# A change to a kernel

A Trainium2 kernel in raw Bass. Each change is traced through the code before it is run; then its result is given, and at the end why.

## The kernel

This version passes the check below. Parts that the changes do not touch are left out, as marked.

~~~python
from contextlib import ExitStack
import numpy as np
import concourse.bass as bass
from concourse import mybir
F32 = mybir.dt.float32
I32 = mybir.dt.int32
U32 = mybir.dt.uint32
U8 = mybir.dt.uint8
ALU = mybir.AluOpType
ACT = mybir.ActivationFunctionType
AX = mybir.AxisListType
P = 128
J = 28
G = 7
QUAD = 4
ENDS, LATE = (4, 3), 3
FD = 64
# ... lines 18 to 27 left out
def at(i, per, k):
    return i * per + k
def hold(e, sem, value, passed):
    e.wait_ge(sem, value)
    e.sem_inc(passed, 1)
def rows_of(i, b, size):
    return bass.ds(i * (2 * size) + b * size, size)
def bcast(ap, axis, n):
    a = ap.unsqueeze(axis)
    shape = list(a.shape)
    shape[axis] = n
    return a.to_broadcast(shape)
class Program:
    def __init__(self, nc, ins, out, n_nodes, real_pp, ctx):
        self.nc, self.ins, self.out, self.ctx = nc, ins, out, ctx
        self.n_nodes = n_nodes
        self.edges_pp = ins["src"].shape[1]
        self.real_pp, self.spare = real_pp, self.edges_pp - real_pp
        self.nodes_pp = ins["x"].shape[0] // P
        self.n_edges = P * self.edges_pp
        self.n_rows = P * self.nodes_pp
        self.chunks = self.edges_pp // J
# ... lines 50 to 54 left out
        self.gather_width = (2 * FD, FD, FD, P)
        def dram(name, shape, dt=F32):
            return nc.dram_tensor(name, shape, dt).ap()
        n, e = self.n_rows, self.n_edges
        self.qv_table = dram("qv_table", [n, 2 * FD])
        self.k_table = dram("k_table", [n, FD])
        self.k_edges = dram("k_edges", [e, FD])
        self.row_at = dram("row_at", [self.chunks // 2, 2 * 2 * P], U32)
        self.er_table = dram("er_table", [n, 2])
        self.er_edges = dram("er_edges", [e, 2])
        self.end_table = dram("end_table", [n, 1])
        self.x_tables = [dram(f"x_table{k}", [n, FD]) for k in (1, 2)]
        self.hidden_table = dram("hidden_table", [n, P])
        self.shape = [(4, 16), (2, 64), (1, 64), (0, 128)]
        self.width = [h * (d + 2) if h else d for h, d in self.shape]
        self.sums = [dram(f"sums{k}", [e, w]) for k, w in enumerate(self.width)]
        def keep(name, shape, dt=F32):
            return ctx.enter_context(nc.sbuf_tensor(name, shape, dt))
        self.x = keep("x_now", [P, self.nodes_pp, FD])
        self.aux = keep("aux_now", [P, self.nodes_pp, FD])
        self.same = keep("same", [P, self.edges_pp])
        self.pen = keep("pen", [P, self.edges_pp])
# ... lines 77 to 83 stand in the diff
        self.x_share = keep("x_share", [P, self.nodes_pp])
        self.mean_share = keep("mean_share", [P, self.nodes_pp])
        self.bias_share = keep("bias_share", [P, self.nodes_pp])
        self.skip_gate = keep("skip_gate", [P, self.nodes_pp])
        self.msg_bias = keep("msg_bias", [P, FD])
        self.eps = keep("eps", [P, 2])
        self.ident = keep("ident", [P, P])
        self.ones = keep("ones", [P, P])
        self.chain = keep("chain", [P, P])
        self.chain_t = keep("chain_t", [P, P])
        self.chain_pen = keep("chain_pen", [P, P])
        self.first = keep("first_dst", [P, 1])
        self.first_index = keep("first_index", [P, 1], U32)
        self.fix_from = keep("fix_from", [P, 1], U32)
        self.fix_to = keep("fix_to", [P, 1], U32)
        self.param = {}
        for name in BC:
            self.param[name] = keep("bc_" + name, [P, int(np.prod(ins[name].shape))])
        self.gate_bias = keep("gate_bias", [P, 1])
        self.slope = keep("prelu_slope", [P, 1])
        self.w_nodes = keep("w_nodes", [P, 2, 4 * FD])
        self.gate_a = keep("gate_a", [P, FD])
# ... lines 106 to 131 left out
def in_turn(groups, *stages, per=1):
    for step in range(per * (groups - 1) + max(lag for lag, _ in stages) + 1):
        for lag, stage in reversed(stages):
            g, off = divmod(step - lag, per)
            if off == 0 and 0 <= g < groups:
                stage(g)
def setup_phase(p, sems):
    nc, ins = p.nc, p.ins
    Q, T = p.find_rows // P, p.nodes_pp
    with ExitStack() as ctx:
        sb = lambda n, s, d=F32: ctx.enter_context(nc.sbuf_tensor(n, s, d))
        sem = lambda n: sems.enter_context(nc.semaphore(n))
# ... lines 144 to 187 left out
        def _(e):
# ... lines 189 to 197 left out
            e.iota(p.lim_i[:, :], pattern=[[0, 1]], base=p.edges_pp, channel_multiplier=p.edges_pp)
            e.iota(p.node_i[:, :], pattern=[[1, T]], base=0, channel_multiplier=T).then_inc(before_in, 1)
        @block.vector
        def _(e):
# ... lines 202 to 217 left out
            e.tensor_reduce(holder[:, :], reached[:, :, :], AX.X, ALU.add)
# ... lines 219 to 247 left out
def search_phase(p, sems):
    nc, ins = p.nc, p.ins
# ... lines 250 to 254 left out
    with ExitStack() as ctx:
        sb = lambda n, s, d=F32: ctx.enter_context(nc.sbuf_tensor(n, s, d))
        sem = lambda n: sems.enter_context(nc.semaphore(n))
        dst_f = sb("dst_f", [P, p.edges_pp + 1])
# ... lines 259 to 282 left out
        xt_ps = ctx.enter_context(nc.psum_tensor("xt_ps", [P, 2, QUAD, P], F32))
        proj_ps = ctx.enter_context(nc.psum_tensor("proj_ps", [P, QUAD, 2, 4 * FD], F32))
        to_pe, from_pe = sem("setup_to_pe"), sem("setup_from_pe")
        s_got = [sem(f"s_got{g}") for g in range(groups)]
        s_end, s_endst, s_last, s_shifted = sem("s_end"), sem("s_endst"), sem("s_last"), sem("s_shifted")
        s_index, s_fix = sem("s_index"), sem("s_fix")
        s_xps, s_xt = sem("s_xps"), sem("s_xt")
        s_proj, s_taken = sem("s_proj"), sem("s_taken")
        s_outst = [sem(f"s_outst{u}") for u in range(outs)]
        stored = lambda u: 32 * len(batches[u::outs])
        aside = sb("aside_numbers", [p.chunks // 2, 2 * P], U32)
        aside_f = sb("aside_f", [p.chunks // 2, 2, 2 * P])
        aside_at = sb("aside_at", [p.chunks // 2, 2, 2 * P], U32)
        s_aside, s_at, s_atst = sem("s_aside"), sem("s_at"), sem("s_atst")
        er_cleared, s_counted = sem("er_cleared"), sem("s_counted")
        s_quartered = sem("s_quartered")
        block = ctx.enter_context(nc.Block(no_gpsimd_drain=True))
        @block.sync
        def _(e):
            def late(to, of):
                e.dma_start(to, of).then_inc(p.late, 16)
                p.lates += 16
# ... lines 305 to 311 stand in the diff
            load(e, p.w1[:, :], ins["L1_gnn_W"])
            for h in range(2):
                load(e, p.w1_heads[h * FD:(h + 1) * FD, :], ins["L1_gnn_W"][:, h * FD:(h + 1) * FD])
            with nc.allow_non_contiguous_dma(reason="four short columns"):
                for k, name in enumerate("lr"):
                    load(e, p.att_cols[:, 2 * k:2 * k + 2], ins[f"L1_gnn_attn_{name}"].rearrange("h d -> d h"))
            for c in range(24, p.chunks):
                clear_chunk(p, e, c)
            column = lambda name: ins[name].unsqueeze(1)
            for k in range(2):
                for n in range(2):
                    late(p.w3_x[n * FD:(n + 1) * FD, n * P + k * FD:n * P + (k + 1) * FD],
                         ins["L3_gnn_msg_w1"][k, 0:FD, :])
                late(p.w3_msg[k * FD:(k + 1) * FD, :], ins["L3_gnn_msg_w2"][k, :, :])
            late(p.w3_um[:, :], ins["L3_gnn_upd_w1"][FD:P, :])
            late(p.w2_mk[:, 0:FD], ins["L2_gnn_W_msg"])
            late(p.w2_mk[:, FD:P], ins["L2_gnn_W_k"])
            with nc.allow_non_contiguous_dma(reason="short columns"):
                for n in range(2):
                    s = slice(n * FD, (n + 1) * FD)
                    late(p.w2_qr[s, s], ins["L2_gnn_W_q"][0:FD, :])
                    late(p.w2_qe[s, s], ins["L2_gnn_W_q"][FD:P, :])
# ... lines 334 to 337 left out
                    late(p.bn_affine[s, 0:1], column("L1_gnn_bn_gamma"))
                    late(p.bn_affine[s, 1:2], column("L1_gnn_bn_beta"))
            for k in range(2):
                e.dma_start(p.er_edges.rearrange("(p j) f -> p (j f)", p=P)[:, k * p.edges_pp:(k + 1) * p.edges_pp],
                            p.zeros[:, 0:p.edges_pp]).then_inc(er_cleared, 16)
            e.wait_ge(s_end, 1)
            e.dma_start(p.end_table.rearrange("(p t) a -> p (t a)", p=P), ends[:, :]).then_inc(s_endst, 16)
            e.wait_ge(s_at, 1)
            e.dma_start(p.row_at, aside_at.rearrange("r n f -> r (n f)")).then_inc(s_atst, 16)
            e.wait_ge(er_cleared, 32)
            e.wait_ge(p.late, p.lates)
            e.wait_ge(s_atst, 16)
        @block.gpsimd
        def _(e):
            for t in range(T):
                if t % G == 0:
                    after(e, s_counted, t // G - ring + 1)
                e.indirect_dma_start(picked[:, t % (ring * G), :], None, ins["dst_table"],
                                     bass.IndirectOffsetOnAxis(ap=p.row_u[:, t:t + 1], axis=0))\
                    .then_inc(s_got[t // G], 16)
            for u in range(outs):
                e.wait_ge(s_outst[u], stored(u))
# ... lines 360 to 366 stand in the diff
            for t in [*range(1, T), 0]:
                if t == 1:
                    e.wait_ge(s_index, 1)
                    e.wait_ge(p.k_cleared, 16 * p.chunks)
                if t == half:
                    e.wait_ge(s_endst, 16)
                    e.indirect_dma_start(fix_f[:, :], None, p.end_table,
                                         bass.IndirectOffsetOnAxis(ap=p.first_index[:, 0:1], axis=0))\
                        .then_inc(s_fix, 16)
                    e.wait_ge(s_index, 2)
                if t == 0:
                    e.wait_ge(s_index, 3)
                e.indirect_dma_start(p.k_edges, bass.IndirectOffsetOnAxis(ap=p.start_ix[:, t:t + 1], axis=0),
                                     k_all[:, t, :], None, bounds_check=p.n_edges - 1,
                                     oob_is_err=False).then_inc(p.k_sent, 16)
        @block.vector
        def _(e):
            e.memset(dst_f[:, 0:1], -1.0)
            e.wait_ge(p.dst_in, 16)
            e.tensor_copy(dst_f[:, 1:], p.dst_i[:, :])
            e.tensor_copy(p.node[:, :], p.node_i[:, :])
            e.tensor_copy(node_ps[:, :], p.node_i[:, :])
# ... lines 389 to 395 left out
            def ends_of(g):
# ... lines 397 to 401 left out
                e.tensor_reduce(count[:, now], compared[:, :, :], AX.X, ALU.add)
# ... lines 403 to 489 left out
            e.tensor_tensor(p.same[:, :], dst_f[:, 1:], dst_f[:, 0:p.edges_pp], ALU.is_equal)
# ... lines 491 to 515 left out
            for g in range(0, T, 2 * G):
# ... lines 517 to 519 left out
                e.tensor_reduce(p.skip_gate[:, g:g + 2 * G], gated, AX.X, ALU.add)
                e.drain()
            e.tensor_copy(fix_lim[:, :], p.lim_i[:, :])
            e.tensor_reduce(chained[:, :], p.chain[:, :], AX.X, ALU.max)
# ... lines 524 to 588 left out
                o, rows = b % outs, slice(8 * b, 8 * b + 2 * len(batches[b]))
                e.wait_ge(s_taken, min(2 * b + 2, len(units)))
                e.dma_start(p.qv_table.rearrange("(p t) f -> p t f", p=P)[:, rows, :],
                            qv_out[o][:, 0:2 * len(batches[b]), :]).then_inc(s_outst[o], 16)
                e.dma_start(p.k_table.rearrange("(p t) f -> p t f", p=P)[:, rows, :], k_all[:, rows, :])\
                    .then_inc(s_outst[o], 16)
            in_turn(len(batches), (0, move), (2, store))
            for u in range(outs):
                e.wait_ge(s_outst[u], stored(u))
class EdgePhase:
    def __init__(self, p, layer, ctx, gather_from, gather_into, parts=1, gathered=None, merged=False):
        nc = p.nc
        self.p, self.k = p, layer
        self.heads, self.depth = p.shape[layer]
        self.width = p.width[layer]
        self.rounds = p.chunks // 2
        self.gather_from, self.gather_into = gather_from, gather_into
        tag = f"edge{layer}"
        self.sb = lambda n, s, d=F32: ctx.enter_context(nc.sbuf_tensor(f"{tag}_{n}", s, d))
        self.ps = lambda n, s: ctx.enter_context(nc.psum_tensor(f"{tag}_{n}", s, F32))
        self.sem = lambda n: ctx.enter_context(nc.semaphore(f"{tag}_{n}"))
        h = self.heads
# ... lines 611 to 618 stand in the diff
        self.gathered = gathered if self.begun else \
            [[self.sem(f"gathered{b}_{c}") for c in range(parts)] for b in (0, 1)]
        self.alone = 2 if self.begun else 0
        self.rows_free = [self.sem(f"rows_free{b}") for b in (0, 1)]
        self.attr_free = [self.sem(f"attr_free{b}") for b in (0, 1)]
        self.ready = [self.sem(f"ready{b}") for b in (0, 1)]
        self.stored = [self.sem(f"stored{b}") for b in (0, 1)]
        self.val_free = [self.sem(f"val_free{b}") for b in (0, 1)]
        self.summed = self.sem("summed")
        self.part_summed, self.tail_ready = self.sem("part_summed"), self.sem("tail_ready")
        self.cut, self.end = 0, J
        self.passed = self.sem("passed")
        self.opening = self.alone + 1
        self.sync_helps = layer in SYNC_HELPS
        self.scalar_step = 1 if layer in SCALAR_HELPS else 2 if layer in SCALAR_HELPS_SECOND else 0
        self.taken_off = 16 * (self.sync_helps + (self.scalar_step > 0))
        wide = p.gather_width[layer]
        self.flat_from = gather_from.rearrange("n f -> (n f)").rearrange("(o n) -> o n", o=1).bitcast(U8)
        self.row_bytes = BYTES * wide
        self.first_at = 2 * P * (1 if wide == P else 0)
        assert p.gather_width[layer] in (FD, P) and gather_from.shape[1] == wide
        if self.sync_helps:
            self.sync_rows = self.sb("sync_rows", [P, wide])
            self.sync_in, self.placed, self.last_in = self.sem("sync_in"), self.sem("placed"), self.sem("last_in")
            self.at_sync, self.at_sync_in = self.sb("at_sync", [1, P], U32), self.sem("at_sync_in")
        if self.scalar_step:
            self.scalar_rows_now = self.sb("scalar_rows", [P, wide])
            self.scalar_in, self.laid, self.other_in = self.sem("scalar_in"), self.sem("laid"), self.sem("other_in")
            self.at_scalar, self.at_scalar_in = self.sb("at_scalar", [1, P], U32), self.sem("at_scalar_in")
# ... lines 648 to 650 left out
        if h:
            by_head = lambda a: a.rearrange("p (h j) -> p h j", h=h)
            self.peak = [self.sb(f"peak{b}", [P, h, J + 1]) for b in (0, 1)]
            self.weight_arg = self.sb("weight_arg", [P, h, J])
            self.decay_arg = self.sb("decay_arg", [P, h, J])
            self.merged = merged
            if self.merged:
                self.pens = by_head(self.sb("pens", [P, h * (J + 1)])[:, :])
                self.scores = by_head(self.in_bank(h * (J + 1)))
                self.pen_now, self.score = self.pens[:, :, 1:], self.scores[:, :, 1:]
                self.pen_of = lambda now: bcast(p.pen[:, now], 1, h)
                self.lag = by_head(self.in_bank(h * J))
            else:
                self.pen_now = self.in_bank(J)
                self.pen_of = lambda now: p.pen[:, now]
                self.score = by_head(self.in_bank(h * J))
                self.lag = by_head(self.in_bank(h * J))
            self.weight = by_head(self.in_bank(h * J))
            self.to_exp, self.weighed, self.decayed = self.sem("to_exp"), self.sem("weighed"), self.sem("decayed")
    def in_bank(self, n):
        at_ = self.taken_of_bank
        self.taken_of_bank += n
        assert self.taken_of_bank <= 512
        return self.bank[:, at_:at_ + n]
# ... lines 675 to 682 stand in the diff
        def store(b, now):
            e.dma_start(out[:, now, :], self.sums[b][:, :, :]).then_inc(self.stored[b], 16)
        for b in (0, 1):
            e.sem_inc(self.stored[b], 1)
            load(b, b)
        def turn(i, helped=False, helps_next=False, others=None):
# ... lines 689 to 701 stand in the diff
                    if b == 0:
                        if helped:
                            hold(e, self.placed, at(i, 16, 16), self.passed)
                        hold(e, self.at_sync_in, at(i - (self.opening - 1), 16, 16), self.passed)
                    self.fetch(e, slice(b * P // 2, (b + 1) * P // 2), self.at_sync, self.sync_rows, self.sync_in)
                hold(e, self.ready[b], at(i, 1, 1), self.passed)
                store(b, rows_of(i, b, J))
        if self.sync_helps:
            self.load_numbers(e, self.opening, 0, self.at_sync, self.at_sync_in)
            for i in range(self.opening):
                turn(i, False, i == self.opening - 1, 16 * (i + 1) if self.scalar_step else None)
            if self.scalar_step == 2:
                pairs = (self.rounds - 1 - self.opening) // 2
                assert self.opening + 2 * pairs == self.rounds - 1
                with e.Fori(0, pairs - 1) as k:
                    turn(k * 2 + self.opening, True, True, at(k, 16, 16 * (self.opening + 1)))
                    turn(k * 2 + (self.opening + 1), True, True)
                turn(self.rounds - 3, True, True, 16 * (self.opening + pairs))
                turn(self.rounds - 2, True, False)
            else:
                with e.Fori(self.opening, self.rounds - 2) as i:
# ... lines 723 to 739 left out
    def by_sync(self, i):
        return self.sync_helps and i in range(self.opening, self.rounds - 1)
# ... lines 742 to 744 left out
    def fetch(self, e, rows, numbers, to, landed):
        for first in range(rows.start, rows.stop, BATCH):
            now = slice(first, min(first + BATCH, rows.stop))
            _, starts = self.p.nc.values_load_multi_w_load_instructions(
                numbers[:, now],
                engines=[e.engine], min_val=0, max_val=self.row_bytes * (self.p.n_rows - 1),
                skip_runtime_bounds_check_because="src holds node numbers below n_nodes")
            for r, start in zip(range(now.start, now.stop), starts):
                e.dma_start(to[r:r + 1, :].bitcast(U8), self.flat_from[:, bass.ds(start, self.row_bytes)])\
                    .then_inc(landed, 16)
    def load_numbers(self, e, i, which, to, landed):
        now = slice(self.first_at + which * P, self.first_at + (which + 1) * P)
        e.dma_start(to[:, :], self.p.row_at[bass.ds(i, 1), now]).then_inc(landed, 16)
    def place(self, e, i, more):
        fetched = i - self.opening
        hold(e, self.sync_in, at(fetched, 16 * P, 16 * P), self.passed)
        if more:
            self.load_numbers(e, i + 1, 0, self.at_sync, self.at_sync_in)
        hold(e, self.rows_free[1], at(i, 1, 1), self.passed)
        e.dma_start(self.gather_into(self.buffer(i, 1)[0], J - 1), self.sync_rows[:, :]).then_inc(self.placed, 16)
    def tell_last(self, e, n):
        e.wait_ge(self.last_in, 16 * n)
        e.sem_inc(self.placed, 16)
    def tell_other(self, e, others):
        hold(e, self.other_in, others, self.scalar_passed)
        e.sem_inc(self.laid, 16)
    def lay_rows(self, e, i, n, more):
        hold(e, self.scalar_in, at(n, 16 * P, 0), self.scalar_passed)
        if more:
            self.load_numbers(e, i + self.scalar_step, 1, self.at_scalar, self.at_scalar_in)
        hold(e, self.rows_free[1], at(i, 1, 1), self.scalar_passed)
        e.dma_start(self.gather_into(self.buffer(i, 1)[0], J - 2), self.scalar_rows_now[:, :]).then_inc(self.laid, 16)
    def fetch_rows(self, e, rows, ready=None):
        if ready is not None:
            i, n, laid = ready
            if laid:
                hold(e, self.laid, at(i, 16, 16), self.scalar_passed)
            hold(e, self.at_scalar_in, at(n, 16, 16), self.scalar_passed)
# ... lines 783 to 801 left out
        quarter = P // 4
        def two(i, k, tells, lays):
            both(i, lay=(i, k, True) if lays else None, tell=None if lays else 16 * (first + 1),
                 rows=(slice(0, quarter), slice(quarter, half)), ready=(i, k, lays))
            both(i + 1, tell=tells, rows=(slice(half, half + quarter), slice(half + quarter, whole)))
        pairs = (self.rounds - 2 - first) // 2
        assert first + 2 * pairs == self.rounds - 2
        two(first, 0, 16 * (first + 2), False)
        with e.Fori(1, pairs) as k:
            two(k * 2 + first, k, at(k, 16, 16 * (first + 2)), True)
        both(self.rounds - 2, lay=(self.rounds - 2, pairs, False))
    def store_cut(self, e):
        first, out = (2 * self.rounds - 1) * J, self.p.sums[self.k].rearrange("(p j) f -> p j f", p=P)
        e.wait_ge(self.cut_laid, 1)
        e.dma_start(out[:, first:first + self.cut, :], self.sums[1][:, 0:self.cut, :]).then_inc(self.stored[1], 16)
    def all_stored(self, b):
        return 16 * (self.rounds + (1 if b and self.cut else 0)) + 1
    def gpsimd(self, e):
        for b in (0, 1):
            e.sem_inc(self.rows_free[b], 1)
        done = self.p.begun if self.begun else 0
        for i in range(self.rounds):
# ... lines 824 to 832 stand in the diff
                        e.wait_ge(self.rows_free[b], i + 1)
                last = self.p.last if n == self.p.chunks - 1 else J
                for j in range(last):
                    aside = b == 1 and n < self.p.chunks - 1
                    last_alone = aside and self.sync_helps and j == J - 1
                    other_alone = aside and self.scalar_step > 0 and j == J - 2
                    if J * n + j < done or (last_alone and self.by_sync(i)) or (other_alone and self.by_scalar(i)):
                        continue
                    landed = self.last_in if last_alone else self.other_in if other_alone else \
                        self.gathered[u][j * self.parts // J]
                    e.indirect_dma_start(self.gather_into(u, j), None, self.gather_from,
                                         bass.IndirectOffsetOnAxis(ap=now[:, j:j + 1], axis=0))\
                        .then_inc(landed, 16)
    def buffer(self, i, b):
        if not self.begun:
            return b, (i, 1, 1)
# ... lines 849 to 855 stand in the diff
            spare = min(max((c + 1) * J // self.parts - self.p.last, 0), J // self.parts)
            if spare < J // self.parts:
                e.wait_ge(self.gathered[u][c], (times * per + more) * columns - 16 * spare)
            return
        off = self.taken_off
        if c < self.parts - 1 or not off:
            e.wait_ge(self.gathered[u][c], at(times, per * columns, more * columns))
            return
        if not self.begun:
            e.wait_ge(self.gathered[u][c], at(i, columns - off * b, columns - off * b))
# ... lines 866 to 880 stand in the diff
            self.wait_part(e, i, b, c)
    def wait_attrs(self, e, i, b, n):
        e.wait_ge(self.attr_in[b], at(i, 16 * n, 16 * n))
    def values(self, b):
        h, d = self.heads, self.depth
        return self.val[b][:, :, 1:].rearrange("p (h d) j -> p h d j", h=h)[:, :, 0:d, :]
    def weights(self, b):
        h, d = self.heads, self.depth
        return self.val[b][:, :, 1:].rearrange("p (h d) j -> p h d j", h=h)[:, :, d, :]
    def clear_carries(self, e):
        for b in (0, 1):
            e.sem_inc(self.val_free[b], 1)
        e.memset(self.val[1][:, :, J], 0.0)
        if self.heads:
            e.memset(self.peak[1][:, :, J], FAR)
            if self.merged:
                e.memset(self.pens[:, :, 0], FAR)
        e.drain()
    def carry_values(self, e, i, b):
        e.wait_ge(self.val_free[b], at(i, 1, 1))
        e.tensor_copy(self.val[b][:, :, 0], self.val[1 - b][:, :, J])
        if self.heads and self.merged:
# ... lines 903 to 908 left out
    def running_softmax(self, e, i, b, first=0, end=J):
        h, peak, score, now = self.heads, self.peak[b], self.score, slice(first, end)
# ... lines 911 to 917 left out
        for n in range(0 if self.merged and whole else h):
            e.tensor_tensor_scan(out=peak[:, n, 1 + first:1 + end], data0=pen, data1=score[:, n, now],
                                 initial=peak[:, n, first:first + 1], op0=ALU.add, op1=ALU.max)
        e.drain()
        e.tensor_tensor(self.weight_arg[:, :, now], score[:, :, now], peak[:, :, 1 + first:1 + end], ALU.subtract)
# ... lines 923 to 927 left out
    def exponentials(self, e, i, b, decay, more=None):
        now = slice(0, J) if more is None else self.columns(more)
        weights = self.weights(b) if more is None else self.by_head(self.part(more))[:, :, self.depth, :]
# ... lines 931 to 937 left out
    def wait_weights(self, e, i, b, more=0):
        e.wait_ge(self.weighed, at(i, 2, 1 + b + more))
    def wait_decay(self, e, i, b, more=0):
        e.wait_ge(self.decayed, at(i, 2, 1 + b + more))
    def columns(self, more):
# ... lines 943 to 961 left out
        now = self.part(more)[:, first:first + n, :].rearrange("p f j -> p (f j)")
# ... lines 963 to 965 left out
        now = self.val[b][:, first:first + n, :].rearrange("p f j -> p (f j)")
# ... lines 967 to 1002 left out
class Chained:
    def __init__(self, ph, peaks_ps, turned_ps, sums_ps):
        self.ph, self.h, self.d, self.n = ph, ph.heads, ph.depth, ph.summed_rows
# ... lines 1006 to 1021 left out
    def gpsimd(self, e, drained=False):
        ph = self.ph
# ... lines 1024 to 1028 left out
        e.indirect_dma_start(self.row[:, :], None, table,
                             bass.IndirectOffsetOnAxis(ap=ph.p.fix_from[:, 0:1], axis=0)).then_inc(self.got, 16)
        e.wait_ge(self.fixed, 1)
        e.indirect_dma_start(table, bass.IndirectOffsetOnAxis(ap=ph.p.fix_to[:, 0:1], axis=0),
# ... lines 1033 to 1035 left out
    def vector(self, e):
        ph, p, h, n = self.ph, self.ph.p, self.h, self.n
# ... lines 1038 to 1049 left out
        e.tensor_reduce(self.reach[:, :], self.wide[:, :, :], AX.X, ALU.max)
# ... lines 1051 to 1093 left out
def edge_phase_0(p):
    nc = p.nc
    rows = 17
    with ExitStack() as ctx:
        tiles = p.qv_tiles
        ph = EdgePhase(p, 0, ctx, p.qv_table, lambda b, j: tiles[b][:, j, :], J // QUAD, p.qv_gathered,
                       merged=True)
# ... lines 1101 to 1107 left out
        product = ph.sb("product", [P, FD, J])
        k_turned, k_used = ph.sem("k_turned"), ph.sem("k_used")
        first_in, x_again = ph.sem("first_in"), ph.sem("x_again")
        ph.split = 2 * rows
        ph.end = -(-p.last // QUAD) * QUAD
        ph.cut, ph.cut_laid, cut_summed = ph.end - 2 * QUAD, ph.sem("cut_laid"), ph.sem("cut_summed")
# ... lines 1114 to 1131 left out
        def _(e):
# ... lines 1133 to 1137 left out
            def chunks(i, both=(0, 1)):
                for b in both:
# ... lines 1140 to 1142 left out
                    for half in (0, 1):
# ... lines 1144 to 1156 left out
                        e.tensor_tensor(product[:, 32 * half:32 * half + 32, :], k_ps[:, :, 1:],
                                        q[:, 32 * half:32 * half + 32, :], ALU.mult)
                        e.drain()
                    e.tensor_reduce(ph.score, product.rearrange("p (h d) j -> p h j d", h=4), AX.X, ALU.add)
# ... lines 1161 to 1178 left out
            def part_of_last(more):
                i, now = ph.rounds - 1, ph.columns(more)
# ... lines 1181 to 1183 left out
                e.tensor_tensor(product[:, :, now], k_rows[:, :, 1 + now.start:1 + now.stop],
                                rows_now[:, now, 0:FD].rearrange("p j f -> p f j"), ALU.mult)
                e.drain()
                e.tensor_reduce(ph.score[:, :, now], product[:, :, now].rearrange("p (h d) j -> p h j d", h=4),
                                AX.X, ALU.add)
# ... lines 1189 to 1216 left out
        def _(e):
            def turn_k(i, b, k):
                e.wait_ge(k_used, at(i, 2, k + 1))
                ph.wait_attrs(e, i if k < 2 else i + 1, b, 1)
                same = p.same[:, bass.ds(i * (2 * J) + k * J, J)]
# ... lines 1222 to 1226 left out
            def both(i, lay=None, tell=None, rows=None, ready=None):
                if lay:
                    ph.lay_rows(e, *lay)
                for b in (0, 1):
# ... lines 1231 to 1235 left out
                    if b == 0 and tell is not None:
# ... lines 1237 to 1250 left out
def edge_phase_1(p):
    nc = p.nc
    rows = 17
    with ExitStack() as ctx:
        g = [ctx.enter_context(nc.sbuf_tensor(f"g{b}", [P, J, FD], F32)) for b in (0, 1)]
        ph = EdgePhase(p, 1, ctx, p.x_tables[0], lambda b, j: g[b][:, j, :], J // QUAD)
        bond = [ph.sb(f"bond{b}", [P, J, FD]) for b in (0, 1)]
        product = ph.sb("product", [P, J, 2, FD])
# ... lines 1259 to 1267 left out
        er = ph.sb("er", [P, p.edges_pp, 2])
        er_in, same_laid = ph.sem("er_in"), ph.sem("same_laid")
        same = bond_banks.rearrange("p n f -> p (n f)")[:, 0:p.edges_pp]
        ph.split = FD + 1 + 17
        ph.end = -(-p.last // QUAD) * QUAD
        ph.cut, ph.cut_laid, cut_summed = ph.end - 3 * QUAD, ph.sem("cut_laid"), ph.sem("cut_summed")
# ... lines 1274 to 1287 left out
        def _(e):
# ... lines 1289 to 1297 left out
            def logits(i, b, begin, end):
# ... lines 1299 to 1307 left out
                e.tensor_tensor(product[:, now, :, :], bcast(g[b][:, now, :], 2, 2),
                                bcast(attn_l, 1, end - begin), ALU.mult)
                e.drain()
                e.tensor_reduce(dots[:, :, now], product[:, now, :, :].rearrange("p j h d -> p h j d"), AX.X, ALU.add)
                e.drain()
            def chunks(i, both=(0, 1), pieces=((0, J),)):
                for b in both:
# ... lines 1315 to 1321 left out
                    e.tensor_tensor(ph.score, damped, joint[:, :, :], ALU.max)
# ... lines 1323 to 1337 left out
            def part_of_last(more):
                i, now = ph.rounds - 1, ph.columns(more)
# ... lines 1340 to 1344 left out
                e.tensor_tensor(product[:, now, :, :], bcast(rows_now, 2, 2), bcast(attn_l, 1, n_now), ALU.mult)
                e.drain()
                e.tensor_reduce(dots[:, :, now], product[:, now, :, :].rearrange("p j h d -> p h j d"), AX.X, ALU.add)
                e.drain()
                columns = slice((2 * i + 1) * J + now.start, (2 * i + 1) * J + now.stop)
                e.tensor_tensor(joint[:, :, now], dots[:, :, now], er[:, columns, :].rearrange("p j h -> p h j"), ALU.add)
# ... lines 1351 to 1353 left out
                e.tensor_tensor(ph.score[:, :, now], damped[:, :, now], joint[:, :, now], ALU.max)
# ... lines 1355 to 1384 left out
        def _(e):
# ... lines 1386 to 1392 left out
            def both(i, lay=None, tell=None, rows=None, ready=None):
                if lay:
                    ph.lay_rows(e, *lay)
                for b in (0, 1):
# ... lines 1397 to 1401 left out
                    if b == 0 and tell is not None:
                        ph.tell_other(e, tell)
            ph.scalar_rounds(e, both)
            i = ph.rounds - 1
            ph.exponentials(e, i, 0, decay)
            lay_bond(i, 1, 1)
            ph.lay_out(e, i, 0)
            ph.exponentials(e, i, 1, cut_decay(0), 0)
            e.wait_ge(cut_summed, 1)
            ph.lay_out_cut(e, lambda to, of: e.activation(to, of, ACT.Copy))
            ph.exponentials(e, i, 1, cut_decay(1), 1)
            ph.lay_out_first(e)
            chained.scalar(e)
def edge_phase_2(p):
    nc = p.nc
    quads = J // QUAD
    per = 2 * quads
    rows = 13
    with ExitStack() as ctx:
        se = [ctx.enter_context(nc.sbuf_tensor(f"se{b}", [P, J, P], F32)) for b in (0, 1)]
        ph = EdgePhase(p, 2, ctx, p.x_tables[1], lambda b, j: se[b][:, j, 0:FD], quads)
        eh = [ph.sb(f"eh{b}", [P, J, FD]) for b in (0, 1)]
        qr = [ph.sb(f"qr{b}", [P, J, FD]) for b in (0, 1)]
        qe = [ph.sb(f"qe{b}", [P, J, FD]) for b in (0, 1)]
        se_t = [ph.sb(f"se_t{u}", [P, QUAD, P]) for u in (0, 1)]
# ... lines 1427 to 1433 stand in the diff
        ps = lambda n: ctx.enter_context(nc.psum_tensor(n, [P, QUAD, P], F32))
        se_ps = [ps(f"se_ps{u}") for u in (0, 1)]
        q_ps = [ps(f"q_ps{u}") for u in (0, 1)]
        mk_ps = [ps(f"mk_ps{u}") for u in (0, 1)]
        joined = ph.sem("joined")
        turned = ph.sem("turned")
        moved = ph.sem("moved")
        multiplied = ph.sem("multiplied")
        taken = ph.sem("taken")
        scored = ph.sem("scored")
        msg_free = ph.sem("msg_free")
        ph.split = 3 * rows
        ph.end = -(-p.last // QUAD) * QUAD
        ph.cut, ph.cut_laid, cut_summed = ph.end - 2 * QUAD, ph.sem("cut_laid"), ph.sem("cut_summed")
        def cut_decay(more):
            wide = 1 + (ph.end - ph.cut if more else ph.cut)
            flat = decay.rearrange("p h f j -> p h (f j)")[:, :, 0:rows * wide]
            return flat.rearrange("p h (f j) -> p h f j", j=wide)
        bank = lambda tile: tile.rearrange("p n f -> p (n f)")
        chained = Chained(ph, bank(se_ps[0]), bank(se_ps[1]), bank(q_ps[0]))
        block = ctx.enter_context(nc.Block(no_gpsimd_drain=True))
        @block.sync
# ... lines 1456 to 1463 left out
        def _(e):
# ... lines 1465 to 1481 left out
            def multiply(i, b, c):
# ... lines 1483 to 1487 left out
                for j in range(QUAD):
                    e.matmul(mk_ps[u][:, j, :], se_t[u][:, j, :], p.w2_mk[:, :], start=True, stop=True)
# ... lines 1490 to 1511 left out
        def _(e):
# ... lines 1513 to 1521 left out
            def take(i, b, c):
# ... lines 1523 to 1526 left out
                e.activation(q_now[u][:, :, :], qo_ps[:, :, :].rearrange("p a (c f) -> p (a c) f", c=2),
                             ACT.Copy)
                e.activation(msg[:, QUAD * c:QUAD * (c + 1), :], mk_ps[u][:, :, 0:FD], ACT.Copy)\
# ... lines 1530 to 1562 left out
        def _(e):
            ph.clear_carries(e)
            kept = decay[:, 0, :, :].rearrange("p f j -> p (f j)")
            x_share, beta = kept[:, 0:p.nodes_pp], kept[:, p.nodes_pp:p.nodes_pp + FD]
            e.tensor_copy(x_share, p.x_share[:, :])
            e.tensor_copy(beta, p.param["L2_gnn_beta"][:, :])
            e.drain()
            e.tensor_tensor(p.aux[:, :, :], p.x[:, :, :], bcast(x_share, 2, FD), ALU.mult)
            e.drain()
            shifts = [tile.rearrange("p n (u f) -> p (n u) f", u=2) for tile in mk_ps]
            for k, first in enumerate(range(0, p.nodes_pp, 2 * QUAD)):
                now = slice(first, min(first + 2 * QUAD, p.nodes_pp))
                n, shift = now.stop - now.start, shifts[k % 2]
                e.tensor_tensor(shift[:, 0:n, :], bcast(beta, 1, n), bcast(p.live[:, now], 2, FD), ALU.mult)
                e.drain()
                e.tensor_tensor(p.aux[:, now, :], p.aux[:, now, :], shift[:, 0:n, :], ALU.add)
            e.drain()
            e.memset(decay[:, :, :, 0], 0.0)
            e.drain()
            e.sem_inc(scored, 2)
            e.sem_inc(msg_free, 1)
            def weigh(i, b, c):
                n = b * quads + c
# ... lines 1586 to 1596 stand in the diff
                e.drain()
                e.tensor_scalar(ph.score, score[:, :, :], 0.125, None, ALU.mult)
                ph.carry_values(e, i, b)
                ph.running_softmax(e, i, b)
                ph.wait_decay(e, i, b)
                e.tensor_tensor(ph.values(b)[:, 0, :, :], msg[:, :, :].rearrange("p j d -> p d j"),
                                bcast(ph.weight[:, 0, :], 1, FD), ALU.mult)
                e.drain().then_inc(msg_free, 1)
                for part in range(5):
                    ph.scan_rows(e, b, rows * part, rows, decay[:, 0, :, :])
                e.drain().then_inc(ph.summed, 1)
            def part_of_last(more):
                i, now = ph.rounds - 1, ph.columns(more)
                for c in range(now.start // QUAD, now.stop // QUAD):
                    weigh(i, 1, c)
                e.drain()
                e.tensor_scalar(ph.score[:, :, now], score[:, :, now], 0.125, None, ALU.mult)
                e.memset(cut_decay(more)[:, :, :, 0], 0.0)
                ph.carry_part(e, i, more)
                ph.running_softmax(e, i, 1, now.start, now.stop)
                ph.wait_decay(e, i, 1, more)
                e.tensor_tensor(ph.by_head(ph.part(more))[:, 0, 0:FD, :], msg[:, now, :].rearrange("p j d -> p d j"),
# ... lines 1619 to 1633 left out
def edge_phase_3(p):
    nc = p.nc
    quads = J // QUAD
    with ExitStack() as ctx:
        g = [ctx.enter_context(nc.sbuf_tensor(f"hidden{b}", [P, J, P], F32)) for b in (0, 1)]
        ph = EdgePhase(p, 3, ctx, p.hidden_table, lambda b, j: g[b][:, j, :], quads)
# ... lines 1640 to 1646 left out
        ph.split = 4 * 16
        ph.end = -(-p.last // QUAD) * QUAD
        ph.cut, ph.cut_laid = ph.end - 2 * QUAD, ph.sem("cut_laid")
# ... lines 1650 to 1673 left out
        def _(e):
# ... lines 1675 to 1678 left out
            def both(i, lay=None, tell=None, rows=None, ready=None):
                if lay:
                    ph.lay_rows(e, *lay)
                for b in (0, 1):
# ... lines 1683 to 1689 left out
                    if b == 0 and tell is not None:
# ... lines 1691 to 1695 left out
            for more in (0, 1):
                now = ph.columns(more)
# ... lines 1698 to 1702 left out
        def _(e):
# ... lines 1704 to 1730 left out
            for more in (0, 1):
                now, keep = ph.columns(more), cut_mask(more)
# ... lines 1733 to 1750 left out
class NodePhase:
    def __init__(self, p, layer, ctx, ends=(G,)):
# ... lines 1753 to 1759 left out
        self.sb = lambda n, s, d=F32: ctx.enter_context(nc.sbuf_tensor(f"{tag}_{n}", s, d))
        self.sem = lambda n: ctx.enter_context(nc.semaphore(f"{tag}_{n}"))
        self.ps = lambda n, s: ctx.enter_context(nc.psum_tensor(f"{tag}_{n}", s, F32))
        self.rows = self.sb("rows", [P, T, p.width[layer]])
        self.gathered = [self.sem(f"gathered{g}") for g in range(self.groups)]
# ... lines 1765 to 1778 left out
    def gather(self, e):
        for g in range(self.groups):
            for t in range(self.first[g], self.first[g] + self.sizes[g]):
                e.indirect_dma_start(self.rows[:, t, :], None, self.p.sums[self.layer],
                                     bass.IndirectOffsetOnAxis(ap=self.p.end_index[:, t:t + 1], axis=0))\
                    .then_inc(self.gathered[g], 16)
    def wait_gathered(self, e, g):
        e.wait_ge(self.gathered[g], 16 * self.sizes[g])
# ... lines 1787 to 1791 left out
        now, share = self.now(g), self.share
# ... lines 1793 to 1798 left out
class Norm:
    def __init__(self, ph, name, square):
        self.ph, self.square = ph, square
        sem = lambda n: ph.sem(f"{name}_{n}")
# ... lines 1803 to 1811 left out
    def sum_squares(self, e, g):
        now = self.ph.now(g)
        e.wait_ge(self.from_square, g + 1)
        e.tensor_reduce(self.ph.var[:, now], self.square[:, now, 0:FD], AX.X, ALU.add).then_inc(self.to_root, 1)
# ... lines 1816 to 1820 left out
        now = self.ph.now(g)
# ... lines 1822 to 1826 left out
    def turn_over(self, e, g, live=None):
# ... lines 1828 to 1831 left out
        if live is not None:
# ... lines 1833 to 1841 left out
def centre(e, a, mean):
    e.tensor_reduce(mean, a, AX.X, ALU.add)
# ... lines 1844 to 1848 left out
        self.ph, self.wide, self.cols = ph, wide, cols
# ... lines 1850 to 1853 left out
        sem = lambda n: ph.sem(f"{name}_{n}")
# ... lines 1855 to 1866 left out
        to, wide, n = self.tile_t[g % 2], self.wide, self.ph.sizes[g]
# ... lines 1868 to 1883 left out
    def __init__(self, ph, name, banks=None, sizes=None):
        self.ph, self.sizes = ph, sizes or ph.sizes
# ... lines 1886 to 1888 left out
        sem = lambda n: ph.sem(f"{name}_{n}")
# ... lines 1890 to 1919 left out
def node_phase_0(p):
    nc = p.nc
    T = p.nodes_pp
    with ExitStack() as ctx:
        ph = NodePhase(p, 0, ctx)
# ... lines 1925 to 1949 left out
        def _(e):
            ph.gather(e)
            for t in range(T):
                if t % G == 0:
                    e.wait_ge(er_ready, t // G + 1)
                e.indirect_dma_start(p.er_edges, bass.IndirectOffsetOnAxis(ap=p.start_ix[:, t:t + 1], axis=0),
# ... lines 1956 to 1958 left out
            e.indirect_dma_start(first_er[:, :], None, p.er_table,
                                 bass.IndirectOffsetOnAxis(ap=p.first_index[:, 0:1], axis=0))\
# ... lines 1961 to 1999 left out
        def _(e):
# ... lines 2001 to 2004 left out
            def aggregate(g):
# ... lines 2006 to 2014 left out
                e.tensor_reduce(gate[:, now], d, AX.X, ALU.add)
# ... lines 2016 to 2056 left out
def node_phase_1(p):
# ... lines 2058 to 2061 left out
    with ExitStack() as ctx:
        ph = NodePhase(p, 1, ctx, ENDS)
# ... lines 2064 to 2138 left out
            def keep(g):
                e.wait_ge(done, g + 1)
                one = firsts[g]
                e.activation(held[:, g, 0:one, :], h_ps[g % 2][:, 0:one, :], ACT.Copy).then_inc(kept, 1)
# ... lines 2143 to 2154 left out
        def _(e):
# ... lines 2156 to 2176 left out
            def count(g):
# ... lines 2178 to 2180 left out
                if g in unpaired:
                    e.bn_stats(stats[0:FD, groups + unpaired.index(g), :], held[0:FD, g, two, :])
# ... lines 2183 to 2225 left out
        ph = NodePhase(p, 2, ctx, ENDS)
# ... lines 2227 to 2356 left out
def node_phase_3(p):
    nc = p.nc
    T = p.nodes_pp
    with ExitStack() as ctx:
        ph = NodePhase(p, 3, ctx, ENDS)
# ... lines 2362 to 2414 left out
        def _(e):
# ... lines 2416 to 2420 left out
            e.tensor_reduce(row_mean[:, 0:1], b2[:, :], AX.X, ALU.add)
            for s in (slice(0, FD), slice(FD, P)):
                e.tensor_reduce(row_mean[s, 1:2], p.w3_upd2[s, s], AX.X, ALU.add)
# ... lines 2424 to 2466 left out
def gnn_program(nc, ins, out, n_nodes, real_pp):
    with ExitStack() as top:
        p = Program(nc, ins, out, n_nodes, real_pp, top)
        with nc.reset_on_exit(), ExitStack() as sems:
# ... lines 2471 to 2477 left out
            with ExitStack() as early:
                early_sb = lambda n, s, d=F32: early.enter_context(nc.sbuf_tensor(n, s, d))
                p.zeros = early_sb("zeros", [P, J * FD])
                p.dst_i = early_sb("dst_i", [P, p.edges_pp], I32)
                p.node_i = early_sb("node_i", [P, p.nodes_pp], I32)
                p.lim_i = early_sb("lim_i", [P, 1], I32)
                p.before = early_sb("before", [P, P])
# ... lines 2485 to 2487 left out
                p.row_u = early_sb("found_row_u", [P, p.nodes_pp], U32)
# ... lines 2489 to 2508 left out
def laid_out(inputs, edges_pp, real_pp, nodes_pp, find):
    n_nodes, n_edges = inputs["x"].shape[0], inputs["src"].shape[0]
    arrays = {}
    def spread(a, spare):
        full = np.full((P * real_pp, *a.shape[1:]), spare, a.dtype)
        full[:n_edges] = a
        wide = np.full((P, edges_pp, *a.shape[1:]), spare, a.dtype)
        wide[:, :real_pp] = full.reshape(P, real_pp, *a.shape[1:])
        return wide
    for name, a in inputs.items():
# ... lines 2519 to 2522 left out
        elif name == "edge_attr_32":
            full = spread(a, 0).reshape(P, edges_pp // J, J // QUAD, QUAD, a.shape[1])
            full = np.ascontiguousarray(full.transpose(1, 3, 4, 2, 0)).reshape(edges_pp // J * P, J // QUAD * P)
        elif name in ("src", "dst") or name.startswith("edge_attr"):
# ... lines 2527 to 2532 left out
    arrays["src"] = arrays["src"].view(np.uint32)
    ends = arrays["src"].reshape(P, edges_pp // (2 * J), 2 * J)[:, :, [2 * J - 1, 2 * J - 2]]
    arrays["src_aside"] = np.ascontiguousarray(ends.transpose(1, 2, 0)).reshape(edges_pp // (2 * J), 2 * P)
    return arrays
def kernel(**inputs):
    import concourse.bacc as bacc
    from concourse.bass_utils import run_bass_kernel_spmd
    n_nodes, n_edges = inputs["x"].shape[0], inputs["src"].shape[0]
    real_pp = -(-n_edges // P)
    edges_pp = -(-real_pp // (2 * J)) * 2 * J
    nodes_pp = -(-(n_nodes + 1) // (P * 2 * G)) * 2 * G
    arrays = laid_out(inputs, edges_pp, real_pp, nodes_pp, (P * HEADS, edges_pp // HEADS))
# ... lines 2545 to 2551 left out
~~~

## The check

Each version is built for the chip and then run in the instruction-level simulator with its race detector on. The run must end, and the outputs must be finite and agree with the reference within bounds. A version can fail by a data race, a semaphore race, a deadlock, NaN or inf, wrong values, a read of memory that it has not written, or a refusal by the build. The simulator fills memory that was never written with NaN and refuses most reads of bytes that still belong to an earlier tile.

## Change 1, to the kernel above

~~~diff
--- before.py
+++ after.py
@@ -77,7 +77,7 @@
         self.node = keep("node_number", [P, self.nodes_pp])
         self.end_index = keep("end_index", [P, self.nodes_pp + 2 * G], U32)
         self.start_ix = keep("start_ix", [P, self.nodes_pp], U32)
-        self.first_src = keep("first_src", [P, 3 * J], U32)
+        self.src = keep("src_now", [P, self.edges_pp], U32)
         self.live = keep("live", [P, self.nodes_pp])
         self.real = keep("real", [P, self.nodes_pp])
         self.degree = keep("degree", [P, self.nodes_pp])
@@ -305,7 +305,7 @@
             load = lambda e, to, of: load_weight(p, e, to, of)
             for c in range(8, 24):
                 clear_chunk(p, e, c)
-            load(e, p.first_src[:, :], ins["src"][:, 0:3 * J])
+            load(e, p.src[:, :], ins["src"][:, :])
             e.dma_start(aside[:, :], ins["src_aside"]).then_inc(s_aside, 16)
             load(e, p.gate_bias[:, :], ins["L0_gnn_bg"].partition_broadcast(P))
             load(e, p.slope[:, :], ins["L0_gnn_prelu_a"].partition_broadcast(P))
@@ -360,7 +360,7 @@
             e.wait_ge(p.loaded, p.loads)
             for n in range(p.begun):
                 e.indirect_dma_start(p.qv_tiles[n // J][:, n % J, :], None, p.qv_table,
-                                     bass.IndirectOffsetOnAxis(ap=p.first_src[:, n:n + 1], axis=0))\
+                                     bass.IndirectOffsetOnAxis(ap=p.src[:, n:n + 1], axis=0))\
                     .then_inc(p.qv_gathered[n // J][n % J // QUAD], 16)
             e.indirect_dma_start(firsts[:, :], None, p.k_table,
                                  bass.IndirectOffsetOnAxis(ap=p.first_index[:, 0:1], axis=0)).then_inc(p.k_first, 16)
@@ -611,8 +611,6 @@
         self.summed_rows = h * (self.depth + 1) if h else self.depth
         self.val = [self.sb(f"val{b}", [P, self.summed_rows, J + 1]) for b in (0, 1)]
         self.sums = [self.sb(f"sums{b}", [P, J, self.width]) for b in (0, 1)]
-        self.index = [self.sb(f"ix{b}", [P, J], U32) for b in (0, 1)]
-        self.index_in = [self.sem(f"index_in{b}") for b in (0, 1)]
         self.attr_in = [self.sem(f"attr_in{b}") for b in (0, 1)]
         self.parts = parts
         self.begun = gathered is not None
@@ -675,8 +673,6 @@
     def sync(self, e, attrs, size=J):
         p = self.p
         out = p.sums[self.k].rearrange("(p j) f -> p j f", p=P)
-        def load_index(b, now):
-            e.dma_start(self.index[b][:, :], p.ins["src"][:, now]).then_inc(self.index_in[b], 16)
         def load(b, n):
             for tiles, of in attrs:
                 e.dma_start(tiles[b], of[:, bass.ds(n * size, size), :]).then_inc(self.attr_in[b], 16)
@@ -689,13 +685,8 @@
             if helped:
                 self.place(e, i, helps_next)
             for b in (0, 1):
-                for c in range(self.parts):
-                    self.wait_part(e, i, b, c, placed=False)
                 if b and self.sync_helps and not helped:
                     self.tell_last(e, i + 1)
-                if b and others is not None:
-                    hold(e, self.other_in, others, self.passed)
-                load_index(b, bass.ds(i * (2 * J) + (2 + b) * J, J))
                 hold(e, self.attr_free[b], at(i, 1, 1), self.passed)
                 load(b, i * 2 + (2 + b))
                 if helps_next:
@@ -824,9 +815,8 @@
             for b in (0, 1):
                 n = 2 * i + b
                 u = self.buffer(i, b)[0]
-                now = self.index[b][:, :] if n >= len(self.gathered) else self.p.first_src[:, n * J:(n + 1) * J]
+                now = self.p.src[:, n * J:(n + 1) * J]
                 if n >= len(self.gathered):
-                    e.wait_ge(self.index_in[b], 16 * i)
                     if self.begun and n in (3, 4):
                         e.wait_ge(self.rows_free[1 - b], 2)
                     else:
@@ -849,7 +839,7 @@
         if isinstance(i, int) and i < 2:
             return ((0, (0, 0, 1)), (1, (0, 0, 1)), (2, (0, 0, 1)), (0, (0, 0, 2)))[2 * i + b]
         return 1 - b, (i, 1, b)
-    def wait_part(self, e, i, b, c, placed=True):
+    def wait_part(self, e, i, b, c):
         u, (times, per, more) = self.buffer(i, b)
         columns = 16 * J // self.parts
         if isinstance(i, int) and (i, b) == (self.rounds - 1, 1):
@@ -866,15 +856,10 @@
         elif isinstance(i, int) and i < 2:
             e.wait_ge(self.gathered[u][c], (columns, columns - off, columns, 2 * columns - off)[2 * i + b])
         else:
-            more = columns if b else -off
-            if placed:
-                e.wait_ge(self.gathered[u][c], at(i, columns - off * b, more))
-            else:
-                hold(e, self.gathered[u][c - 1], at(i, columns, columns * b), self.passed)
-                hold(e, self.gathered[u][c], at(i, columns - off * b, more), self.passed)
-        if b and placed and self.sync_helps:
+            e.wait_ge(self.gathered[u][c], at(i, columns - off * b, columns if b else -off))
+        if b and self.sync_helps:
             e.wait_ge(self.placed, at(i, 16, 16))
-        if b and placed and self.scalar_step:
+        if b and self.scalar_step:
             e.wait_ge(self.laid, at(i, 16, 16))
     def wait_gathered(self, e, i, b):
         for c in range(self.parts):
@@ -1427,7 +1412,7 @@
         q_t = [ph.sb(f"q_t{u}", [P, QUAD, P]) for u in (0, 1)]
         q_now = [ph.sb(f"q_now{u}", [P, QUAD, FD]) for u in (0, 1)]
         msg = ph.sb("msg", [P, J, FD])
-        product = ph.sb("product", [P, J, FD])
+        product = [ph.sb(f"product{u}", [P, QUAD, FD]) for u in (0, 1)]
         score = ph.sb("score", [P, 1, J])
         decay = ph.in_bank(rows * (J + 1)).rearrange("p (h f j) -> p h f j", h=1, f=rows)
         qo_ps = ctx.enter_context(nc.psum_tensor("qo_ps", [P, 2, P], F32))
@@ -1586,11 +1571,11 @@
                 u = n % 2
                 e.wait_ge(taken, at(i, per, n + 3))
                 now = slice(QUAD * c, QUAD * (c + 1))
-                e.tensor_tensor(product[:, now, :], mk_ps[u][:, :, FD:], q_now[u][:, :, :], ALU.mult)
+                e.tensor_tensor(product[u][:, :, :], mk_ps[u][:, :, FD:], q_now[u][:, :, :], ALU.mult)
                 e.scalar_tensor_tensor(msg[:, now, :], mk_ps[u][:, :, 0:FD], 0.01, msg[:, now, :],
                                        ALU.mult, ALU.max).then_inc(scored, 1)
                 e.drain()
-                e.tensor_reduce(score[:, 0, now], product[:, now, :], AX.X, ALU.add)
+                e.tensor_reduce(score[:, 0, now], product[u][:, :, :], AX.X, ALU.add)
             def chunk(i, b):
                 for c in range(quads):
                     weigh(i, b, c)
~~~

### Trace

1. Hunks in order.
 - `first_src` [P, 84] becomes `src` [P, edges_pp], U32, kept for the whole program.
 - The sync load now brings in all of `ins["src"]`.
 - The `begun` gathers take offsets from `p.src`.
 - `index` (two tiles) and `index_in` (two semaphores) go.
 - `load_index` goes.
 - `turn` loses the `wait_part(..., placed=False)` holds, the `other_in` hold and the index load.
 - The gpsimd loop takes offsets from `p.src` and drops its `index_in[b]` wait.
 - `wait_part` loses `placed`.
 - In phase 2, `product` [P, J, FD] becomes two tiles [P, QUAD, FD], and `weigh` uses `product[u]`.

2. Are the `p.src` bytes written before the first read? The writer is `load(e, p.src[:, :], ins["src"][:, :])` on sync. gpsimd does `e.wait_ge(p.loaded, p.loads)` before the first `begun` gather, and the sync body is traced earlier, so `p.loads` already counts this load. Later phases read on the same gpsimd stream after that wait. The shape [P, edges_pp] matches on both sides, and `now` for chunk n ends at (n+1)·28 ≤ edges_pp. No printed line writes `p.src` again, so the old reason for holding index tiles is gone. Closed.

3. Space. Growth is edges_pp·4 − 336 bytes per partition, minus 224 for the two index tiles in the edge phases. Phase 2 also returns 7168 − 2048 = 5120. edges_pp is set by left-out input sizes, so no total can be formed.

4. `product[u]` in `weigh`: can the write for n+2 overtake the reduce for n? For n = 0, tile 0 is written, a drain follows, and the reduce reads tile 0. n = 1 writes tile 1, a disjoint tile, and its own `e.drain()` comes after the reduce of n = 0. n = 2 then writes tile 0 behind that drain. Across b, n goes 6 → 7 (u 0 → 1); across rounds 13 → 0 (u 1 → 0). `part_of_last` starts at n = 7 after n = 6. Alternation never breaks. The operands are [P, 4, 64] against `mk_ps[u][:, :, FD:]` and `q_now[u]`, with one PSUM input as before. The reduce gives [P, 4] into `score[:, 0, now]`. Closed by the drain in each `weigh`.

5. Waits that went with `index_in`. Formerly gpsimd at chunk n could start only after sync had issued `load_index` in turn i−1. In that turn, sync had already passed the gathered holds, and for b = 1 also `tell_last` (wait on `last_in`) and the `other_in` hold. So `index_in` also told gpsimd that counts of the previous turn had been seen. What replaces that? Only `rows_free`.

6. Layers without `begun` (two buffers). Chunk n = 2i+b waits `rows_free[b] >= i+1`; the initial inc makes this "buffer b freed i times". For n = 3 (i = 1, b = 1) it needs `rows_free[1] >= 2`, so chunk 1 has been consumed. Its consumer waits `self.placed` at 16 (`if b and self.sync_helps`), and `placed` rises to 16 only in `tell_last(e, 1)` after `wait_ge(last_in, 16)`. Likewise `laid` rises after the `other_in` wait. The second `last_in` increment is thus behind the first wait. In a layer with both helpers, i = 10 has the sync and scalar fetches, and gpsimd touches neither semaphore there. At the last round chunk `p.chunks − 1` is excluded from `aside`. Ordered.

7. Layer 0, with `begun`: three buffers, `alone` 2, `opening` 3. The tuple `(columns, columns - off, columns, 2 * columns - off)` shows that n = 1 and n = 3 leave their aside rows out of `gathered`. Where the layer has helpers, gpsimd sends those rows for i = 0, 1, 2 to `last_in` (j = 27) and `other_in` (j = 26). `SYNC_HELPS` and the scalar sets are left out. But the `off` terms exist in the `begun` branch, which only layer 0 reaches, and they are zero unless it has helpers.

8. gpsimd by hand in layer 0. n = 0 and the front of n = 1 are already begun. n = 1, j = 26: `other_in` +16. n = 1, j = 27: `last_in` +16. n = 2: 2 is below `len(self.gathered)` = 3, so no wait. n = 3: buffer 0, and the branch `if self.begun and n in (3, 4)` waits `self.rows_free[1 - b]`, that is `rows_free[0] >= 2`. This says that chunk 0 was consumed; it says nothing of chunk 1. Then n = 3, j = 26 and j = 27 add the second 16 to `other_in` and `last_in`.

9. Where are the first 16 seen? Sync turn 0 runs b = 0 first: attr_free, load, `hold(e, self.ready[0], 1)`, store. Only then, at b = 1, comes `tell_last(e, 1)` with `wait_ge(last_in, 16)`. Could `rows_free[0] >= 2` imply this wait has passed? The consumer of chunk 0 has b = 0, so `wait_part` does not ask for `placed` or `laid`. The exact place of the `rows_free[0]` increment is left out. For it to follow `tell_last(1)`, it would have to come from work on chunk 1, and chunk 0's rows are done before that. The chain does not exist in the printed lines.

10. In the version before, n = 3 also had `e.wait_ge(self.index_in[b], 16 * i)` = `index_in[1] >= 16`. That load stood in turn 0 after `tell_last(e, 1)` and after the `other_in` hold at 16. That was the missing chain, and the change deletes it.

11. Does queue order save it? The two `last_in` transfers both come from gpsimd. The Trainium skill's DMA page states that transfers on one queue are not ordered in completion, and that two in-flight DMAs sharing a semaphore can let a wait for 16 pass on a mix of both. So `last_in >= 16` can be met partly by chunk 3's row before chunk 1's row has landed. The wait by scalar on `other_in` for 16 has the same shape.

12. Remaining places. n = 4 waits `rows_free[1] >= 2`, after chunk 1, so its gathers into buffer 1 are ordered. n = 5 waits `rows_free[1] >= 3`, after chunk 3, so the third `last_in` increment follows `tell_last(2)`. `gathered[0]` takes n = 3 only after chunk 0 was freed. `attr_in` loads remain behind `attr_free`. Fewer holds cannot add a cycle: `passed` gets fewer increments, and no printed line waits on it.

13. Weighing: the data reads and tile reuse hold up, and `p.src` is safe behind `p.loaded`. The fault is in layer 0, where chunk 3's increments of `last_in` and `other_in` are no longer ordered behind the first waits for 16. The forecast is a semaphore race reported there. The doubt lies in the left-out helper sets and in how strictly the detector treats one gpsimd queue.

Verdict before the run: it fails with a semaphore race (chance of passing: 29 in 100).

### Result

The version failed with a semaphore race.

~~~text
SemaphoreRace: Pool (I-3722) increments semaphore 194:edge0_other_in from 16 to 32 and is not ordered after Activation (I-8492)'s wait for it >= 16, which can be met by Pool (I-3553) (incremented it to 16) and also by this update: on hardware the wait may pass after either.
~~~

## Trying a fix

Steps 8 to 10 found it: I-3722 is likely chunk 3's `other_in` gather (16 to 32), unordered against the Activation's wait for 16. Chunk 3 needs proof of both first waits; `placed` and `laid` give it without waiting for chunk 1's consumption. `last_in` has the same slip.

~~~diff
--- before.py
+++ after.py
@@ -820,4 +820,8 @@
                     if self.begun and n in (3, 4):
                         e.wait_ge(self.rows_free[1 - b], 2)
+                        if n == 3 and self.sync_helps:
+                            e.wait_ge(self.placed, 16)
+                        if n == 3 and self.scalar_step:
+                            e.wait_ge(self.laid, 16)
                     else:
                         e.wait_ge(self.rows_free[b], i + 1)
~~~

`placed` and `laid` reach 16 only after the waits for 16 on `last_in` and `other_in`, so chunk 3's increments come behind both. Chunk 1 needs the same two counts before chunk 3 is consumed, so no cycle should form. Later increments of `placed` and `laid` follow the counted ones on their issuing engines. No memory is added. The remaining risk is a second race among left-out lines, hidden by the first; it weighs little beside the closed chain. Chance of passing: 87 in 100.

The patched version passed the check.

The run confirms that waiting on `placed` and `laid` clears the reported race in the simulator; the patched version was not run on a chip. It cures the fault, keeping full `src` and leaving the index loads out. The waits precede the loop over `j`, so all of chunk 3's gathers are held though only its two aside rows need it, and that overlap is given up. No run tested the `placed` wait alone. That `tell_other` tells 16 in round 0 rests on left-out lines. The try asked for more than the rule does: chunk 3 need not follow both first waits, since order after the increments that they counted is enough.

## Why change 1 failed

For a wait for at least a count, a further increment is safe when it is ordered after the wait or after the increments that the wait counted; the message shows an increment ordered after neither. The Trainium skill's DMA page supports the rule: two DMAs in flight on one semaphore can fill a count of 16 from a mix of their engines. Before the change, Pool's `index_in` wait held chunk 3 behind sync's load, and that load behind sync's own waits for 16 on `last_in` and `other_in`, so chunk 3's `other_in` increment came after the one that Activation's wait counted.

On a chip. Nothing printed makes chunk 1's row land before chunk 3's gather is issued, so a chip could tell `laid` early and read a stale row.

The trace in hindsight. The forecast was right. Steps 8 to 11 decided it. Step 12's "no printed line waits on it" stands for the printed lines: `place` and `turn` only pass `self.passed` to `hold`, which increments it. Step 6 is false where it orders a second `last_in` increment in the layers without `begun`: `opening` is 1 there, so `by_sync(1)` makes Pool skip that row and there is no such increment; its finding that these layers are ordered does not depend on it. Step 7 left the helper sets open; the message's `edge0_other_in` settles that layer 0 has the scalar helper, but not that it has the sync helper, on which `last_in` and the printed calls of `turn` with `others` rest. Step 9 rested on the left-out place of the `rows_free[0]` increment; the result agrees with it. The `last_in` fault named beside it is not in the message; the patched version waits on `placed` there, so lacks it.

To carry over. When a load and its semaphore are removed, list every wait that stood before that load on its issuing engine, and check that each shared DMA semaphore's next increment is still ordered after the wait for the last count, or after the increments that this wait counted.
